# A change to a kernel

A Trainium2 kernel in raw Bass. Each change is traced through the code before it is run; then its result is given, and at the end why.

## The inputs

From the reference program:

~~~python
kernel_name = 'mk_gps_d1_gnn_r8_bff6d9'
~~~

The reference program's inputs, by name, type and shape:

~~~text
x: float32 [384, 1024]
src: int32 [12288]
dst: int32 [12288]
edge_type_5: int32 [12288]
L0_gnn_edge_type_weights: float32 [4]
L0_gnn_wq: float32 [1024, 1024]
L0_gnn_bq: float32 [1024]
L0_gnn_wk: float32 [1024, 1024]
L0_gnn_bk: float32 [1024]
L0_gnn_wv: float32 [1024, 1024]
L0_gnn_bv: float32 [1024]
L0_gnn_wiq: float32 [1024, 1024]
L0_gnn_biq: float32 [1024]
L0_gnn_wik: float32 [1024, 1024]
L0_gnn_bik: float32 [1024]
L0_gnn_wiv: float32 [1024, 1024]
L0_gnn_biv: float32 [1024]
L0_gnn_wo: float32 [1024, 1024]
L0_gnn_bo: float32 [1024]
L0_mix_Wq: float32 [1024, 1024]
L0_mix_bq: float32 [1024]
L0_mix_Wk: float32 [1024, 1024]
L0_mix_bk: float32 [1024]
L0_mix_Wv: float32 [1024, 1024]
L0_mix_bv: float32 [1024]
L0_mix_Wo: float32 [1024, 1024]
L0_mix_bo: float32 [1024]
L0_ffn_base_W: float32 [1024, 1024]
L0_ffn_base_b: float32 [1024]
L0_ffn_disc_mu: float32 [8, 1024]
L0_ffn_disc_sigma: float32 [8, 1024]
L0_ffn_down_W: float32 [8, 1024, 64]
L0_ffn_down_b: float32 [8, 64]
L0_ffn_up_W: float32 [8, 64, 1024]
L0_ffn_up_b: float32 [8, 1024]
L0_ffn_conv_W: float32 [8, 1024, 1024]
L0_ffn_conv_b: float32 [8, 1024]
~~~

## The kernel

This version passes the check below. Parts that the changes do not touch are left out, as marked.

~~~python
from contextlib import ExitStack
import concourse.bass as bass
from concourse import mybir
F32 = mybir.dt.float32
F32R = mybir.dt.float32r
I32 = mybir.dt.int32
U32 = mybir.dt.uint32
ALU = mybir.AluOpType
ACT = mybir.ActivationFunctionType
X = mybir.AxisListType.X
ds = bass.ds
P = 128
N = 384
D = 1024
NT = N // P
KB = D // P
HD = 64
HALF = 512
E = 12288
CH = E // P
CJ = 3
STEPS = CH // CJ
STREAMS = 4
DEEP = CH // STREAMS
QUARTERS = (1, 2, 3, 0)
DEAD = 262144.0
EXPERTS = 8
R = 64
EPS = 1e-5
SCALE = 1.0 / HD ** 0.5
ABSENT = -1e30
SLOTS = 3
WARM = 21
FILL = 4
FIRST = 32
QUAD = 32
NQ = P // QUAD
JOBS = 40
SPARE = 4
A_SLOTS = (0, 1, 2, SLOTS + SPARE - 1)
A_USES = [(A_SLOTS[a % 4], a // 4) for a in range(FIRST)]
A_BANKS = (0, 1, 6, 7)
DEPTH = len(A_SLOTS) - 1
def slot_use(r):
    return r % SLOTS, FIRST // 4 + r // SLOTS
V2_JOBS = ((0, 1, 2, 3), (5, 6, 7, 8))
K2_FIRST = 4
def pair_jobs(j):
    first = 9 + 4 * j
    if j == KB - 1:
        return None, first + 1, first, first + 2
    return first, first + 1, first + 2, first + 3
TAIL = [slot_use(JOBS + b) for b in range(23)]
SPARE_FIRST = (0, 0, 0, FIRST // 4)
C_USES = TAIL[:16]
E_USES = [(SLOTS + n, SPARE_FIRST[n]) for n in range(SPARE)] + TAIL[16:20]
V_USES = [(SLOTS + n, SPARE_FIRST[n] + 1) for n in range(SPARE)] + TAIL[20:23] + [(SLOTS, 2)]
BIAS_ROW = 96
def score_bank(h, t):
    return 1 if h and t == NT - 1 else 2 + 3 * h + t
V2_BANKS = ((2, 3, 4), (5, 6, 7))
C_BANKS = ((3, 4, 6), (0, 5, 2))
E_BANKS = ((3, 2, 6), (0, 4, 5))
V_BANKS = (1, 7)
LN_BANKS = ((6, 4, 2), (6, 4, 0))
C_ID, C_TRI, C_ONES, C_EIDX, C_ONE, C_ALL = 0, 128, 256, 384, 392, 520
def gps_layer(nc, x, out, weights, conv, down, upT, up_b, down_b, conv_b, disc, bias_cols,
              rows, edge_weights, edge_rows, edge_cols, consts):
    with ExitStack() as ctx:
        def sb(name, shape, dt):
            return ctx.enter_context(nc.sbuf_tensor(name, shape, dt))
        def sem(name):
            return ctx.enter_context(nc.semaphore(name))
        key_dram = nc.dram_tensor("key_dram", [CH, P], F32, kind="Internal").ap()
        turn_dram = [nc.dram_tensor(f"turn{h}", [P, NT * N], F32, kind="Internal").ap() for h in range(2)]
        tables = [nc.dram_tensor(f"table{g}", [N * N, 1], F32, kind="Internal").ap() for g in range(STREAMS)]
# ... lines 77 to 82 left out
        T2 = [sb(f"T2_{c}", [P, KB, N], F32R) for c in ("hi", "lo")]
        Q2 = sb("Q2", [P, KB, N], F32)
        V2 = sb("V2", [P, KB, N], F32)
        mask = sb("mask", [P, NT, N], F32)
        U = sb("U", [P, 6 * D], F32)
# ... lines 88 to 94 left out
        sq_q = U[:, 2304:2688]
        sq_k = U[:, 2688:3072]
        mix_v = U[:, 3072:3456]
# ... lines 98 to 104 left out
        feat = [T2[c][:, KB - 1, :] for c in range(2)]
# ... lines 106 to 113 left out
        ew_t = sb("ew_t", [P, 8], F32)
        v2f = V2[:].rearrange("p k n -> p (k n)")
        erow_i = v2f[0:CH, 0:2 * P].bitcast(I32)
        erow = v2f[0:CH, 2 * P:4 * P]
        ecol_i = v2f[:, 4 * P:4 * P + 3 * CH].bitcast(I32)
        v2_rows = v2f.rearrange("p (t d) -> p t d", t=NT)
        ecol = v2f[:, 1536:1536 + 3 * CH]
        ekey = v2f[:, 1824:1824 + CH]
        evalue = sb("evalue", [P, CH], F32)
        typed = [evalue[:]] + [v2f[:, 1024 + c * CH:1024 + (c + 1) * CH] for c in range(4)]
        dup = v2f[:, 1920:1920 + CH]
        where = sb("where", [P, CH], I32)
        stats = sb("stats", [P, NT, 2, 6], F32)
# ... lines 127 to 133 left out
        PS = ctx.enter_context(nc.psum_tensor("PS", [P, 8, HALF], F32))
# ... lines 135 to 203 left out
        vh_ready = sem("vh_ready")
        vs_ready = sem("vs_ready")
# ... lines 206 to 222 left out
        o_summed = sem("o_summed")
        oh_ready = sem("oh_ready")
        ol_ready = sem("ol_ready")
        sq_done = sem("sq_done")
        sq_summed = sem("sq_summed")
        feat_exp = sem("feat_exp")
        feat_hi = sem("feat_hi")
        feat_ready = sem("feat_ready")
        coeff_done = sem("coeff_done")
        mixv_ready = sem("mixv_ready")
        mix_ready = sem("mix_ready")
        mh_ready = sem("mh_ready")
        ml_ready = sem("ml_ready")
# ... lines 236 to 274 left out
        def _(sp):
            def load_weights(slot, use, src):
                sp.wait_ge(lo_ready[slot], use + 1)
                sp.dma_start(raw[slot][:], src).then_inc(w_in[slot], 16)
# ... lines 279 to 283 left out
            load_weights(*A_USES[1], weights[1])
            sp.dma_start(cst[:, C_TRI:C_ALL], consts[:, C_TRI:C_ALL]).then_inc(cst_in, 16)
            sp.dma_start(erow_i, edge_rows).then_inc(edges_in, 16)
            sp.dma_start(ecol_i, edge_cols).then_inc(edges_in, 16)
            sp.dma_start(bias[:], bias_cols).then_inc(const_in, 16)
            sp.dma_start(disc_in[:], disc).then_inc(const_in, 16)
            load_weights(*A_USES[2], weights[2])
# ... lines 291 to 304 left out
            def blocks_out(j, h):
                sp.wait_ge(block_ready, j * 6 + 3 * h + 3)
                if j:
                    sp.wait_ge(turned_in[h], 64 * j)
                sp.dma_start(turn_dram[h], blocks).then_inc(block_out, 16)
            def turned_back(j, h):
                sp.wait_ge(block_out, 16 * (2 * j + h + 1))
                if h and j:
                    sp.wait_ge(pT_ready, 2 * j)
                for c in range(NQ):
                    sp.dma_start(landing[h][c * QUAD:(c + 1) * QUAD, :].rearrange("j (a y) -> j a y", a=NQ),
                                 turn_dram[h].rearrange("(a j) (c y) -> c j a y", a=NQ, c=NQ)[c]
                                 ).then_inc(turned_in[h], 16)
# ... lines 318 to 326 left out
                load_weights(*slot_use(n + 2), weights[34 + n])
                turned_back(j, 1)
                load_weights(*slot_use(n + 3), weights[35 + n])
            for b in range(5, 16):
                load_weights(*C_USES[b], weights[72 + b])
                if b == 5:
                    sp.wait_ge(vs_ready, KB)
                if b == 7:
                    sp.wait_ge(score_read, KB * 6 + 1)
                if 5 <= b < 9:
                    load_weights(*E_USES[(b - 5)], weights[72 + 16 + (b - 5)])
            for e in range(4, 8):
                load_weights(*E_USES[e], weights[72 + 16 + e])
# ... lines 340 to 357 left out
        def _(pool):
            def split_lo(slot, use):
                pool.wait_ge(hi_ready[slot], use + 1)
                pool.tensor_tensor(w_lo[slot][:], raw[slot][:], w_hi[slot][:].bitcast(F32),
                                   ALU.subtract).then_inc(lo_ready[slot], 1)
            pool.dma_start(ew[:], edge_weights.partition_broadcast(P)).then_inc(ew_in, 16)
            given = [(lo_ready[s], 1) for s in range(SLOTS + SPARE)] + [
# ... lines 365 to 387 left out
                if g == 0:
                    pool.wait_ge(lo_ready[A_SLOTS[3]], FIRST // 4 + 1)
                pool.dma_start(into, tables[g].rearrange("(t p n) o -> p t (n o)", t=NT, p=P)).then_inc(
                    table_in[g - 1] if g else first_mask_in, 16)
            def mix_lo(j):
                pool.wait_ge(mh_ready, j + 1)
                pool.tensor_tensor(T2[1][:, j, :], mix_v, T2[0][:, j, :].bitcast(F32),
                                   ALU.subtract).then_inc(ml_ready, 1)
            def out_lo(j):
                pool.wait_ge(oh_ready, j + 1)
                high, low = (T0[c][:, j, :].rearrange("p (t a i) -> p a t i", t=NT, a=NQ) for c in range(2))
                pool.tensor_tensor(low, attn_o.rearrange("p (a t i) -> p a t i", t=NT, a=NQ), high.bitcast(F32),
                                   ALU.subtract).then_inc(ol_ready, 1)
            def values(j):
                mine = v2_rows[:, :, j * P:(j + 1) * P].rearrange("p t (h d) -> p t h d", h=2)
                pool.wait_ge(v_copied, 2 * NT)
                if j:
                    pool.wait_ge(pv_done, 2 * j)
                pool.tensor_copy(vs[:, :, :, 0:HD], mine).then_inc(vh_ready, 1)
                pool.wait_ge(vh_ready, j + 1)
                pool.tensor_tensor(vs[:, :, :, HD:P], mine, vs[:, :, :, 0:HD].bitcast(F32),
                                   ALU.subtract).then_inc(vs_ready, 1)
            for j in range(KB):
                if j:
                    pool.wait_ge(vs_ready, j)
                    mix_lo(j - 1)
                    pool.wait_ge(ml_ready, j)
                values(j)
                if j:
                    pool.wait_ge(vs_ready, j + 1)
                    out_lo(j - 1)
                    pool.wait_ge(ol_ready, j)
                if j == KB - 1:
                    pool.wait_ge(ql_ready, KB)
                    pool.dma_start(row_bo, rows[0:2, :].partition_broadcast(P)).then_inc(rows_in, 16)
            mix_lo(KB - 1)
            pool.wait_ge(ml_ready, KB)
            pool.wait_ge(pT_ready, KB * 2 - 1)
            pool.wait_ge(block_ready, KB * 6)
            pool.wait_ge(feat_ready, KB)
            pool.dma_start(x_rows, x.rearrange("(t p) d -> p t d", p=P)).then_inc(xr_in, 16)
            out_lo(KB - 1)
            pool.wait_ge(ol_ready, KB)
            pool.wait_ge(w_used[C_USES[15][0]], C_USES[15][1] + 2)
            pool.memset(t0l[:, 0:2 * D].bitcast(F32), 0.0).then_inc(aug_zero, 1)
            pool.wait_ge(aug_zero, 1)
# ... lines 434 to 446 left out
        def _(act):
            def split_hi(slot, use):
                act.wait_ge(w_in[slot], use * 16 + 16)
                act.wait_ge(w_used[slot], use + 1)
                act.activation(w_hi[slot][:], raw[slot][:], ACT.Copy).then_inc(hi_ready[slot], 1)
            def guess_rstd(n):
                t = n % NT
                act.wait_ge(var_ready, t + 3)
                act.activation(rstd[:, 1, t:t + 1], rstd[:, 0, t:t + 1], ACT.Sqrt).then_inc(rstd_guess, 1)
            def norm_rows(which, done):
                guess_rstd(NT * which)
                guess_rstd(NT * which + 1)
                act.wait_ge(rstd_ready, 2)
                act.activation(xn_rows[:, 1, :], x_rows[:, 1, :], ACT.Identity, scale=rstd[:, 2, 1:2],
                               bias=rstd[:, 3, 1:2]).then_inc(done, 1)
                guess_rstd(NT * which + 2)
            def turned(t, which=0):
                b = LN_BANKS[which][t]
                return PS[:, b:b + 2, :].rearrange("p b (k n) -> p (b k) n", k=4), slice(t * P, (t + 1) * P)
            for t in range(NT):
                act.dma_start(x_rows[:, t, HALF:D], x[t * P:(t + 1) * P, HALF:D]).then_inc(x_in[t][1], 16)
            act.dma_start(cst[:, 0:C_TRI], consts[:, 0:C_TRI]).then_inc(id_in, 16)
            act.wait_ge(warm_ready, 1)
            act.activation(tiny[:, 24:25], w_lo[2][:, 0:1].bitcast(F32), ACT.Sqrt)
# ... lines 471 to 477 left out
            for t in range(NT):
                act.wait_ge(xt_turned, t + 1)
                banks, r = turned(t)
                ks = slice(0, 4 if t == 2 else KB)
                act.activation(xT[0][:, ks, r], banks[:, ks, :], ACT.Copy).then_inc(xt_hi, 1)
                if t == 0:
                    split_hi(*A_USES[0])
# ... lines 485 to 507 left out
            def v2_out(half):
                slot, use = slot_use(V2_JOBS[half][3])
                for t in range(NT):
                    if half and t < NT - 1:
                        act.wait_ge(v_tile, t + 1)
                    else:
                        act.wait_ge(w_used[slot], use + 2)
                    act.activation(v2_rows[:, t, half * HALF:(half + 1) * HALF], PS[:, V2_BANKS[half][t], :],
                                   ACT.Copy).then_inc(v_copied, 1)
            def k2_hi(j, r):
                slot, use = slot_use(r)
                act.wait_ge(w_used[slot], use + 2)
                act.activation(k_part[0], PS[:, 0, 0:N], ACT.Identity,
                               bias=bias[:, 4 * KB + j:4 * KB + j + 1]).then_inc(kh_ready, 1)
            def q2_hi(j):
                if j:
                    act.wait_ge(score_done, 6 * j)
                act.activation(q_part[0][:], Q2[:, j, :], ACT.Copy).then_inc(qh_ready, 1)
            for r in range(9):
                if r < 8:
# ... lines 528 to 537 left out
            def turned_hi(j, h):
                act.wait_ge(turned_in[h], 64 * (j + 1))
                act.wait_ge(pv_done, 2 * j + h)
                act.activation(probT[0][:].rearrange("p m (a x) -> p a m x", a=NQ),
                               landing[h].rearrange("p (a m x) -> p a m x", a=NQ, m=NT),
                               ACT.Copy).then_inc(pT_hi, 1)
            def pair(j):
                rk, rq, rm, rv = pair_jobs(j)
                last = j == KB - 1
                ahead = [slot_use(9 + 4 * j + n) for n in range(1, 5)]
                def exps(h):
                    act.wait_ge(nmax_ready, j * 2 + (h + 1))
                    for t in range(NT):
                        act.activation(prob[:, h, t, :], prob[:, h, t, :], ACT.Exp, bias=nmax[:, h, t:t + 1],
                                       scale=SCALE, accum_out=ssum[:, h, t:t + 1]).then_inc(exp_done, 1)
                def normalise(h):
                    act.wait_ge(recip_done, j * 2 + (h + 1))
                    for t in range(NT):
                        act.activation(prob[:, h, t, :], prob[:, h, t, :], ACT.Copy,
                                       scale=rsum[:, h, t:t + 1]).then_inc(prob_ready, 1)
                def square(dst, bank, n, r):
                    slot, use = slot_use(r)
                    act.wait_ge(w_used[slot], use + 2)
                    act.activation(dst, PS[:, bank, 0:N], ACT.Square,
                                   bias=bias[:, n * KB + j:n * KB + j + 1]).then_inc(sq_done, 1)
                split_hi(*ahead[0])
                split_hi(*ahead[1])
                if not last:
                    q2_hi(j + 1)
                exps(0)
                exps(1)
                if last:
                    split_hi(*ahead[2])
                else:
                    k2_hi(j + 1, rk)
                normalise(0)
                if j:
                    pv_copy(j - 1, 0)
                    turned_hi(j - 1, 1)
                normalise(1)
                if j:
                    mix_hi(j - 1)
                    act.wait_ge(feat_ready, j)
                square(sq_q, 1, 6, rq)
                if not last:
                    split_hi(*ahead[2])
                square(sq_k, 0, 7, rm)
                if j:
                    pv_copy(j - 1, 1)
                act.wait_ge(sq_summed, j + 1)
                act.activation(sq_q, sq_q, ACT.Exp, scale=-0.5).then_inc(feat_exp, 1)
                act.wait_ge(feat_exp, j + 1)
                act.activation(feat[0], sq_q, ACT.Copy).then_inc(feat_hi, 1)
                split_hi(*ahead[3])
                turned_hi(j, 0)
                if j:
                    out_hi(j - 1)
                mix_value(j, rv)
            def mix_value(j, rv):
                slot, use = slot_use(rv)
                act.wait_ge(w_used[slot], use + 2)
                if j:
                    act.wait_ge(ml_ready, j)
                act.activation(mix_v, PS[:, 1, 0:N], ACT.Identity,
                               bias=bias[:, 8 * KB + j:8 * KB + j + 1]).then_inc(mixv_ready, 1)
            def pv_copy(j, h):
                act.wait_ge(pv_done, j * 2 + (h + 1))
                if j and h == 0:
                    act.wait_ge(ol_ready, j)
                rows_in_psum = slice(64 * (1 - h), 64 * (1 - h) + 64)
                act.activation(attn_o[64 * h:64 * h + 64, :], PS[rows_in_psum, 7, 0:N],
                               ACT.Copy).then_inc(pv_copied, 1)
            def mix_hi(j):
                act.wait_ge(mix_ready, j + 2)
                act.activation(T2[0][:, j, :], mix_v, ACT.Copy).then_inc(mh_ready, 1)
            def out_hi(j):
                act.wait_ge(o_summed, j * 2 + 3)
                act.activation(T0[0][:, j, :].rearrange("p (t a i) -> p a t i", t=NT, a=NQ),
                               attn_o.rearrange("p (a t i) -> p a t i", t=NT, a=NQ), ACT.Copy).then_inc(oh_ready, 1)
            for j in range(KB):
                pair(j)
            mix_hi(KB - 1)
            split_hi(*C_USES[2])
            split_hi(*C_USES[3])
            pv_copy(KB - 1, 0)
            turned_hi(KB - 1, 1)
            split_hi(*C_USES[4])
            pv_copy(KB - 1, 1)
            out_hi(KB - 1)
            def x2_high(t):
                act.wait_ge(x2_turned, t + 1)
                banks, r = turned(t, 1)
                act.activation(xT[0][:, :, r], banks, ACT.Copy).then_inc(x2_hi, 1)
            def x2_copy(t):
                act.wait_ge(x2_done, t + 1)
                banks, r = turned(t, 1)
                act.activation(xn_T[:, :, r], banks, ACT.Copy).then_inc(x2_copied, 1)
            act.wait_ge(pv_done, 2 * KB)
            for b in range(5, 16):
# ... lines 637 to 664 left out
            act.wait_ge(hdown_done, 1)
            act.activation(h_low[0:R, :], PS[R:2 * R, 7, 0:N], ACT.Copy).then_inc(hlow_ready, 1)
            split_hi(*V_USES[5])
            act.wait_ge(h_step, 2)
            act.activation(hT[0][0:R, :], h_sum[0:R, :], ACT.Copy).then_inc(hT_hi, 1)
            split_hi(*V_USES[6])
            split_hi(*V_USES[7])
            for half in range(2):
                slot, use = V_USES[4 * half + 3]
                act.wait_ge(w_used[slot], use + 2)
                act.activation(pc[0][0:BIAS_ROW, half * HALF:(half + 1) * HALF], PS[0:BIAS_ROW, V_BANKS[half], :],
                               ACT.Copy).then_inc(pc_hi, 1)
        @block.vector
        def _(dve):
            normed = [0]
            def step(ins):
                normed[0] += 1
                ins.then_inc(norm_step, 1)
                dve.wait_ge(norm_step, normed[0])
            def half_stats(t, c):
                dve.bn_stats(stats[:, t, c, :], x_rows[:, t, c * HALF:(c + 1) * HALF]).then_inc(norm_step, 1)
                normed[0] += 1
            def row_stats(t):
                dve.wait_ge(norm_step, normed[0])
                step(dve.bn_aggr(mv[:, t, :], stats[:, t, :, :].rearrange("p c s -> p (c s)")))
                dve.tensor_scalar(rstd[:, 0, t:t + 1], mv[:, t, 1:2], EPS, None, ALU.add).then_inc(var_ready, 1)
# ... lines 691 to 703 left out
            def turned(t, which=0):
                b = LN_BANKS[which][t]
                return PS[:, b:b + 2, :].rearrange("p b (k n) -> p (b k) n", k=4), slice(t * P, (t + 1) * P)
            dve.memset(w_lo[2][:, 0:P + HALF].bitcast(F32), 0.0).then_inc(warm_ready, 1)
            def first_stats(t):
                for c in range(2):
                    dve.wait_ge(x_in[t][c], 16)
                    half_stats(t, c)
            def first_var(ts):
                dve.wait_ge(norm_step, normed[0])
                for t in ts:
                    dve.bn_aggr(mv[:, t, :], stats[:, t, :, :].rearrange("p c s -> p (c s)")).then_inc(norm_step, 1)
                normed[0] += len(ts)
                dve.wait_ge(norm_step, normed[0])
                c = slice(ts[0], ts[-1] + 1)
                dve.tensor_scalar(rstd[:, 0, c], mv[:, c, 1], EPS, None, ALU.add).then_inc(var_ready, 1)
            def first_roots(ts, guess):
                c = slice(ts[0], ts[-1] + 1)
                v, y, z = (rstd[:, n, c] for n in range(3))
                dve.wait_ge(rstd_guess, guess)
                step(dve.reciprocal(y, y))
                step(dve.tensor_tensor(z, y, v, ALU.mult))
                step(dve.scalar_tensor_tensor(out=z, in0=z, scalar=-0.5, in1=y, op0=ALU.mult, op1=ALU.mult))
                step(dve.scalar_tensor_tensor(out=z, in0=z, scalar=1.5, in1=y, op0=ALU.add, op1=ALU.mult))
# ... lines 728 to 739 left out
            def split_weights(slot, use):
                dve.wait_ge(hi_ready[slot], use + 1)
                dve.tensor_tensor(w_lo[slot][:], raw[slot][:], w_hi[slot][:].bitcast(F32),
                                  ALU.subtract).then_inc(lo_ready[slot], 1)
# ... lines 744 to 810 left out
            def default_diagonal():
                dve.wait_ge(first_mask_in, 16)
                dve.wait_ge(id_in, 16)
                for t in range(NT):
                    dve.scalar_tensor_tensor(out=bare[:, t, :], in0=mask[:, t, t * P:(t + 1) * P], scalar=ABSENT,
                                             in1=ident, op0=ALU.is_equal, op1=ALU.mult).then_inc(diag_step, 1)
                dve.wait_ge(diag_step, NT)
                for t in range(NT):
                    dve.copy_predicated(mask[:, t, t * P:(t + 1) * P], bare[:, t, :].bitcast(U32),
                                        ew[:, 3:4].broadcast_to([P, P])).then_inc(diag_step, 1)
                dve.wait_ge(diag_step, 2 * NT)
            def merge_table(g):
                dve.wait_ge(table_in[g], 16)
                dve.tensor_scalar(present, later[g], ABSENT, None, ALU.not_equal).then_inc(mask_step, 1)
                dve.wait_ge(mask_step, 2 * g + 1)
                dve.copy_predicated(mask[:].rearrange("p t n -> p (t n)"),
                                    present.bitcast(U32).rearrange("p t n -> p (t n)"),
                                    later[g].rearrange("p t n -> p (t n)")).then_inc(mask_step, 1)
                dve.wait_ge(mask_step, 2 * g + 2)
# ... lines 830 to 842 left out
            def k2_lo(j):
                dve.wait_ge(kh_ready, j + 1)
                dve.scalar_tensor_tensor(out=k_part[1], in0=PS[:, 0, 0:N],
                                         scalar=bias[:, 4 * KB + j:4 * KB + j + 1], in1=k_part[0].bitcast(F32),
                                         op0=ALU.add, op1=ALU.subtract).then_inc(kl_ready, 1)
            def q2_lo(j):
                dve.wait_ge(qh_ready, j + 1)
                dve.tensor_tensor(q_part[1][:], Q2[:, j, :], q_part[0][:].bitcast(F32),
                                  ALU.subtract).then_inc(ql_ready, 1)
# ... lines 852 to 862 left out
            def pv_sum(j, h):
                r = slice(64 * h, 64 * h + 64)
                dve.wait_ge(pv_copied, j * 2 + (h + 1))
                dve.scalar_tensor_tensor(out=attn_o[r, :], in0=PS[r, 7, 0:N],
                                         scalar=bias[r, 5 * KB + j:5 * KB + j + 1], in1=attn_o[r, :],
                                         op0=ALU.add, op1=ALU.add).then_inc(o_summed, 1)
            def turned_lo(j, h):
                dve.wait_ge(pT_hi, 2 * j + h + 1)
                dve.tensor_tensor(probT[1][:].rearrange("p m (a x) -> p a m x", a=NQ),
                                  landing[h].rearrange("p (a m x) -> p a m x", a=NQ, m=NT),
                                  probT[0][:].rearrange("p m (a x) -> p a m x", a=NQ).bitcast(F32),
                                  ALU.subtract).then_inc(pT_ready, 1)
            def pair(j):
                last = j == KB - 1
                ahead = [slot_use(9 + 4 * j + n) for n in range(1, 5)]
                def softmax_in(h):
                    if j and h == 0:
                        dve.wait_ge(pT_ready, 2 * j - 1)
                    if j and h:
                        dve.wait_ge(block_ready, 6 * j)
                    for t in range(NT):
                        dve.wait_ge(score_done, j * 6 + (2 * t + h + 1))
                        dve.memset(tiny[:, 26 + 3 * h + t:27 + 3 * h + t], 0.0)
                        dve.tensor_tensor_reduce(prob[:, h, t, :], PS[:, score_bank(h, t), 0:N], mask[:, t, :], 1.0,
                                                 3.0 * ABSENT, ALU.add, ALU.max,
                                                 smax[:, h, t:t + 1]).then_inc(score_read, 1)
                    dve.wait_ge(score_read, j * 6 + (3 * h + 4))
                    dve.tensor_scalar(nmax[:, h, :], smax[:, h, :], -SCALE, None, ALU.mult).then_inc(nmax_ready, 1)
                def reciprocals(h):
                    dve.wait_ge(exp_done, j * 6 + (3 * h + 3))
                    dve.reciprocal(rsum[:, h, :], ssum[:, h, :]).then_inc(recip_done, 1)
                def turn_blocks(h):
                    dve.wait_ge(block_out, 16 * (2 * j + h))
                    for t in range(NT):
                        dve.wait_ge(prob_ready, j * 6 + 3 * h + t + 1)
                        dve.transpose(blocks.rearrange("p (c m t i) -> p t m c i", c=NQ, m=NT, t=NT)[:, t],
                                      prob[:, h, t, :].rearrange("p (m c i) -> p m c i", m=NT, c=NQ)
                                      ).then_inc(block_ready, 1)
                softmax_in(0)
                softmax_in(1)
                split_weights(*ahead[0])
                split_weights(*ahead[1])
                reciprocals(0)
                reciprocals(1)
                if last:
                    split_weights(*ahead[2])
                else:
                    q2_lo(j + 1)
                    k2_lo(j + 1)
                turn_blocks(0)
                if j:
                    pv_sum(j - 1, 0)
                    turned_lo(j - 1, 1)
                turn_blocks(1)
                if not last:
                    split_weights(*ahead[2])
                dve.wait_ge(sq_done, 2 * j + 2)
                dve.tensor_tensor(sq_q, sq_q, sq_k, ALU.add).then_inc(sq_summed, 1)
                if j:
                    pv_sum(j - 1, 1)
                dve.wait_ge(feat_hi, j + 1)
                dve.tensor_tensor(feat[1], sq_q, feat[0].bitcast(F32), ALU.subtract).then_inc(feat_ready, 1)
                split_weights(*ahead[3])
                turned_lo(j, 0)
                dve.wait_ge(coeff_done, j + 1)
                dve.wait_ge(mixv_ready, j + 2)
                dve.tensor_tensor(mix_v, PS[:, 0, 0:N], mix_v, ALU.mult).then_inc(mix_ready, 1)
            for j in range(KB):
                pair(j)
            split_weights(*C_USES[2])
            split_weights(*C_USES[3])
            pv_sum(KB - 1, 0)
            turned_lo(KB - 1, 1)
            split_weights(*C_USES[4])
            pv_sum(KB - 1, 1)
            def add_rows(r):
                if r:
                    dve.wait_ge(res_ready, r * NT)
                for t in range(NT):
                    dve.tensor_tensor(x_rows[:, t, :], x_rows[:, t, :], row_bo[:, r, :], ALU.add).then_inc(res_ready, 1)
            def add_sums(half, t):
                c = slice(half * HALF, (half + 1) * HALF)
                if half and t < NT - 1:
                    dve.wait_ge(c_done, t + 1)
                else:
                    slot, use = C_USES[8 * half + 7]
                    dve.wait_ge(w_used[slot], use + 2)
                dve.tensor_tensor(x_rows[:, t, c], PS[:, C_BANKS[half][t], :], x_rows[:, t, c],
                                  ALU.add).then_inc(x2_ready, 1)
            def x2_low(t):
                dve.wait_ge(x2_hi, t + 1)
                banks, r = turned(t, 1)
                dve.tensor_tensor(xT[1][:, :, r], banks, xT[0][:, :, r].bitcast(F32),
                                  ALU.subtract).then_inc(x2_done, 1)
            for b in range(5, 16):
                split_weights(*C_USES[b])
# ... lines 959 to 993 left out
            def lstep(ins):
                ls[0] += 1
                ins.then_inc(loss_step, 1)
                dve.wait_ge(loss_step, ls[0])
# ... lines 998 to 1027 left out
            def split_p(half):
                c = slice(half * HALF, (half + 1) * HALF)
                dve.wait_ge(pc_hi, half + 1)
                dve.tensor_tensor(pc[1][0:BIAS_ROW, c], PS[0:BIAS_ROW, V_BANKS[half], :],
                                  pc[0][0:BIAS_ROW, c].bitcast(F32), ALU.subtract).then_inc(pc_ready, 1)
# ... lines 1033 to 1054 left out
            def final_rows(half):
                c = slice(half * HALF, (half + 1) * HALF)
                for t in range(NT):
                    dve.wait_ge(y_done, half * NT + t + 1)
                    dve.tensor_tensor(x_rows[:, t, c], PS[:, E_BANKS[half][t], :], x_rows[:, t, c],
                                      ALU.add).then_inc(y_ready, 1)
# ... lines 1061 to 1063 left out
        def _(pe):
            def turn(t, turned, which=0, halves=False):
                for k in range(KB):
                    last = pe.transpose(PS[:, LN_BANKS[which][t] + k // 4, (k % 4) * P:(k % 4 + 1) * P],
                                        xn_rows[:, t, k * P:(k + 1) * P], ident)
                    if halves and k == 3:
                        last.then_inc(turned, 1)
                last.then_inc(turned, 1)
            def column_job(slot, use, src, bank):
                o = PS[:, bank, 0:N]
                pe.wait_ge(hi_ready[slot], use + 1)
                for part in range(2):
                    for k in range(KB):
                        pe.matmul(o, w_hi[slot][:, k * P:(k + 1) * P], src[part][:, k, :],
                                  start=(k == 0 and part == 0), stop=False)
                pe.wait_ge(lo_ready[slot], use + 2)
                for k in range(KB):
                    wl = w_lo[slot][:, k * P:(k + 1) * P]
                    last = pe.matmul(o, wl, src[0][:, k, :], start=False, stop=(k == KB - 1))
                last.then_inc(w_used[slot], 1)
            def rows_of(bank, src, weights_in, part, slot, kp, k2, t, start, stop):
                return pe.matmul(bank, src[part][:, 2 * kp + k2, t * P:(t + 1) * P],
                                 weights_in[slot][:, k2 * HALF:(k2 + 1) * HALF], start=start, stop=stop)
            def row_block(slot, use, src, banks, kp, first, final=False):
                pe.wait_ge(hi_ready[slot], use + 1)
                for part in range(2):
                    for k2 in range(2):
                        for t in range(NT):
                            rows_of(banks[t], src, w_hi, part, slot, kp, k2, t,
                                    first and part == 0 and k2 == 0, False)
                pe.wait_ge(lo_ready[slot], use + 2)
                for k2 in range(2):
                    for t in range(NT):
                        last = rows_of(banks[t], src, w_lo, 0, slot, kp, k2, t, False, final and k2 == 1)
                last.then_inc(w_used[slot], 1)
# ... lines 1099 to 1126 left out
            def first_part(r, ks):
                for k in ks:
                    pe.matmul(PS[:, A_BANKS[0], r], w_hi[A_SLOTS[0]][:, k * P:(k + 1) * P],
                              xT[0][:, k, r], start=(r.start == 0 and k == 0), stop=False)
            def whole_part(a, wide, part, start, stop):
                for k in range(KB):
                    last = pe.matmul(PS[:, A_BANKS[a], 0:N], wide[A_SLOTS[a]][:, k * P:(k + 1) * P],
                                     xT[part][:, k, :], start=(start and k == 0), stop=(stop and k == KB - 1))
                return last
# ... lines 1136 to 1171 left out
            def scores(j):
                pe.wait_ge(ql_ready, j + 1)
                pe.wait_ge(kl_ready, j + 1)
                for t in range(NT):
                    if j == 0:
                        pe.wait_ge(v_copied, NT + t + 1)
                    if t == NT - 1:
                        pe.wait_ge(mixv_ready, j + 1)
                    for n, (qc, kc) in enumerate(((0, 0), (1, 0), (0, 1))):
                        for h in range(2):
# ... lines 1182 to 1186 left out
            def pv(j, h):
                pe.wait_ge(pT_ready, j * 2 + (h + 1))
                pe.wait_ge(vs_ready, j + 1)
                pe.wait_ge(o_summed, j * 2 + (h + 1))
                for m in range(NT):
                    for part in range(2):
                        last = pe.matmul(PS[:, 7, 0:N], vs[:, m, h, :], probT[part][:, m, :],
                                         start=(m == 0 and part == 0), stop=(m == NT - 1 and part == 1))
                last.then_inc(pv_done, 1)
            def coefficients(j):
                pe.wait_ge(feat_hi, j + 1)
                pe.matmul(PS[:, 0, 0:N], head_ones[:], feat[0], start=True, stop=False)
                pe.wait_ge(feat_ready, j + 1)
                pe.matmul(PS[:, 0, 0:N], head_ones[:], feat[1], start=False, stop=True).then_inc(coeff_done, 1)
            pe.wait_ge(aprep, 3)
            for j in range(KB):
                rk, rq, rm, rv = pair_jobs(j)
                last_pair = j == KB - 1
                scores(j)
                if j:
                    pv(j - 1, 0)
                if last_pair:
                    pe.wait_ge(mix_ready, j + 1)
                    column_job(*slot_use(rm), xT, 0)
                    pe.wait_ge(score_read, j * 6 + 7)
                    column_job(*slot_use(rq), xT, 1)
                    pe.wait_ge(ml_ready, 2)
                    row_block(*C_USES[0], T2, [PS[:, b, :] for b in C_BANKS[0]], 0, True)
                else:
                    pe.wait_ge(mix_ready, j + 1)
                    column_job(*slot_use(rk), T1, 0)
                    pe.wait_ge(score_read, j * 6 + 7)
                    column_job(*slot_use(rq), xT, 1)
                    pe.wait_ge(kl_ready, j + 2)
                    column_job(*slot_use(rm), xT, 0)
                if j:
                    pv(j - 1, 1)
                pe.wait_ge(sq_done, 2 * j + 1)
                column_job(*slot_use(rv), xT, 1)
                pe.wait_ge(sq_done, 2 * j + 2)
                coefficients(j)
            for half in range(2):
                banks = [PS[:, b, :] for b in C_BANKS[half]]
                uses = C_USES[8 * half:8 * half + 8]
                for b in range(half == 0, 5 if half else 8):
                    pe.wait_ge(ol_ready if b >= 4 else ml_ready, 2 * (b % 4) + 2)
                    row_block(*uses[b], T2 if b < 4 else T0, banks, b % 4, b == 0, b == 7)
                    if half == 0 and b in (1, 2):
# ... lines 1235 to 1264 left out
            def y_sums(half):
                c = slice(half * HALF, (half + 1) * HALF)
                pe.wait_ge(pc_ready, half + 1)
                for t in range(NT):
                    r = slice(t * P, (t + 1) * P)
                    o = PS[:, E_BANKS[half][t], :]
                    pe.matmul(o, hT[0][:, r], pc[0][:, c], start=False, stop=False)
                    pe.matmul(o, hT[1][:, r], pc[0][:, c], start=False, stop=False)
                    pe.matmul(o, hT[0][:, r], pc[1][:, c], start=False, stop=True).then_inc(y_done, 1)
            def x_down():
                pe.wait_ge(down_ready, 1)
                for k in range(KB):
                    for part in range(2):
                        last = pe.matmul(PS[:, 7, 0:N], wd[:, k, :], xT[part][:, k, :],
                                         start=(k == 0 and part == 0), stop=(k == KB - 1 and part == 1))
                last.then_inc(hdown_done, 1)
# ... lines 1281 to 1300 left out
            y_sums(1)
def columns(w):
    return w.reshape(KB, P, KB, P).transpose(2, 1, 0, 3).reshape(KB, P, D)
def halves(w):
    return w.reshape(4, 2, P, 2, HALF).transpose(3, 0, 2, 1, 4).reshape(8, P, D)
def kernel(**inputs):
    import numpy as np
    import concourse.bacc as bacc
    from concourse.bass_utils import run_bass_kernel_spmd
    a = {k.replace("L0_", ""): np.asarray(v) for k, v in inputs.items()}
    first = [columns(a["gnn_" + n].T) for n in ("wq", "wk", "wv", "wiq")]
    v2, k2 = halves(a["gnn_wiv"].T), columns(a["gnn_wik"].T)
    mixer = [columns(a["mix_" + n]) for n in ("Wq", "Wk", "Wv")]
    pairs = [v2[0:4], k2[0:1], v2[4:8]]
    for j in range(KB - 1):
        pairs += [k2[j + 1:j + 2]] + [m[j:j + 1] for m in mixer]
    pairs += [mixer[n][KB - 1:KB] for n in (1, 0, 2)]
    wo, mo = halves(a["gnn_wo"].T), halves(a["mix_Wo"])
    outs = [mo[0:4], wo[0:4], mo[4:8], wo[4:8]]
    weights = np.concatenate(first + pairs + outs + [halves(a["ffn_base_W"].T)])
    conv = np.concatenate([halves(a["ffn_conv_W"][e].T) for e in range(EXPERTS)])
    names = ["gnn_bq", "gnn_bk", "gnn_bv", "gnn_biq", "gnn_bik", "gnn_biv", "mix_bq", "mix_bk", "mix_bv"]
    disc = np.stack([a["ffn_disc_mu"], a["ffn_disc_sigma"]]).reshape(2, EXPERTS, KB, P)
    edges = [e.reshape(STREAMS, DEEP, P)[list(QUARTERS)].transpose(1, 0, 2).reshape(CH, P)
             for e in (a["src"], a["dst"], a["edge_type_5"])]
    lane = np.arange(P)
    consts = np.zeros((P, C_ALL), np.float32)
    consts[:, C_ID:C_ID + P] = np.eye(P)
    consts[:, C_TRI:C_TRI + P] = lane[None, :] > lane[:, None]
    consts[:, C_ONES:C_ONES + P] = lane[None, :] // HD == lane[:, None] // HD
    consts[:, C_EIDX:C_EIDX + EXPERTS] = np.arange(EXPERTS)
    consts[:, C_ONE:C_ONE + P] = 1.0
    arrays = {
        "x": a["x"],
        "weights": weights,
        "conv": conv,
        "down": a["ffn_down_W"].reshape(EXPERTS, KB, P, R).transpose(0, 2, 1, 3),
        "upT": a["ffn_up_W"].reshape(EXPERTS, R, KB, P).transpose(0, 3, 2, 1),
        "up_b": a["ffn_up_b"].reshape(EXPERTS, KB, P).transpose(0, 2, 1),
        "down_b": a["ffn_down_b"].reshape(EXPERTS, R, 1),
        "conv_b": a["ffn_conv_b"],
        "disc": disc.transpose(3, 0, 1, 2),
        "bias_cols": np.concatenate([a[n].reshape(KB, P) for n in names]).T,
        "rows": np.stack([a["gnn_bo"], a["mix_bo"], a["ffn_base_b"]]),
        "edge_weights": a["gnn_edge_type_weights"],
        "edge_rows": np.concatenate(edges[:2], axis=1),
        "edge_cols": np.concatenate([e.T for e in edges], axis=1),
        "consts": consts,
    }
    arrays = {k: np.ascontiguousarray(v) for k, v in arrays.items()}
    nc = bacc.Bacc("TRN2", target_bir_lowering=False, num_devices=1)
    args = {k: nc.dram_tensor(k, v.shape, mybir.dt.from_np(v.dtype), kind="ExternalInput").ap()
            for k, v in arrays.items()}
    out = nc.dram_tensor("out", (N, D), F32, kind="ExternalOutput").ap()
# ... lines 1355 to 1358 left out
~~~

## The check

Each version is built for the chip and then run in the instruction-level simulator with its race detector on. The run must end, and the outputs must be finite and agree with the reference within bounds. A version can fail by a data race, a semaphore race, a deadlock, NaN or inf, wrong values, a read of memory that it has not written, or a refusal by the build. The simulator fills memory that was never written with NaN and refuses most reads of bytes that still belong to an earlier tile.

## Change 1, to the kernel above

~~~diff
--- before.py
+++ after.py
@@ -41,10 +41,14 @@
 A_USES = [(A_SLOTS[a % 4], a // 4) for a in range(FIRST)]
 A_BANKS = (0, 1, 6, 7)
 DEPTH = len(A_SLOTS) - 1
+def adds(j):
+    return j - j // GROUP
 def slot_use(r):
     return r % SLOTS, FIRST // 4 + r // SLOTS
 V2_JOBS = ((0, 1, 2, 3), (5, 6, 7, 8))
 K2_FIRST = 4
+GROUP = 4
+SHARE = HD // GROUP
 def pair_jobs(j):
     first = 9 + 4 * j
     if j == KB - 1:
@@ -117,6 +121,10 @@
         erow = v2f[0:CH, 2 * P:4 * P]
         ecol_i = v2f[:, 4 * P:4 * P + 3 * CH].bitcast(I32)
         v2_rows = v2f.rearrange("p (t d) -> p t d", t=NT)
+        feat_sum = v2_rows[:, :, 0:P]
+        rows_of_three = "p (t n) -> p t n"
+        def raw_value(j):
+            return v2_rows[:, :, j * P:(j + 1) * P] if j else mix_v.rearrange(rows_of_three, t=NT)
         ecol = v2f[:, 1536:1536 + 3 * CH]
         ekey = v2f[:, 1824:1824 + CH]
         evalue = sb("evalue", [P, CH], F32)
@@ -226,6 +234,7 @@
         sq_done = sem("sq_done")
         sq_summed = sem("sq_summed")
         feat_exp = sem("feat_exp")
+        feat_added = sem("feat_added")
         feat_hi = sem("feat_hi")
         feat_ready = sem("feat_ready")
         coeff_done = sem("coeff_done")
@@ -330,7 +339,7 @@
             for b in range(5, 16):
                 load_weights(*C_USES[b], weights[72 + b])
                 if b == 5:
-                    sp.wait_ge(vs_ready, KB)
+                    sp.wait_ge(ml_ready, KB)
                 if b == 7:
                     sp.wait_ge(score_read, KB * 6 + 1)
                 if 5 <= b < 9:
@@ -391,7 +400,8 @@
                     table_in[g - 1] if g else first_mask_in, 16)
             def mix_lo(j):
                 pool.wait_ge(mh_ready, j + 1)
-                pool.tensor_tensor(T2[1][:, j, :], mix_v, T2[0][:, j, :].bitcast(F32),
+                high, low = (T2[c][:, j, :].rearrange(rows_of_three, t=NT) for c in range(2))
+                pool.tensor_tensor(low, raw_value(j), high.bitcast(F32),
                                    ALU.subtract).then_inc(ml_ready, 1)
             def out_lo(j):
                 pool.wait_ge(oh_ready, j + 1)
@@ -408,10 +418,10 @@
                 pool.tensor_tensor(vs[:, :, :, HD:P], mine, vs[:, :, :, 0:HD].bitcast(F32),
                                    ALU.subtract).then_inc(vs_ready, 1)
             for j in range(KB):
-                if j:
+                if j >= GROUP:
                     pool.wait_ge(vs_ready, j)
-                    mix_lo(j - 1)
-                    pool.wait_ge(ml_ready, j)
+                    mix_lo(j - GROUP)
+                    pool.wait_ge(ml_ready, j - GROUP + 1)
                 values(j)
                 if j:
                     pool.wait_ge(vs_ready, j + 1)
@@ -420,11 +430,12 @@
                 if j == KB - 1:
                     pool.wait_ge(ql_ready, KB)
                     pool.dma_start(row_bo, rows[0:2, :].partition_broadcast(P)).then_inc(rows_in, 16)
-            mix_lo(KB - 1)
-            pool.wait_ge(ml_ready, KB)
+            for j in range(KB - GROUP, KB):
+                mix_lo(j)
+                pool.wait_ge(ml_ready, j + 1)
             pool.wait_ge(pT_ready, KB * 2 - 1)
             pool.wait_ge(block_ready, KB * 6)
-            pool.wait_ge(feat_ready, KB)
+            pool.wait_ge(feat_ready, KB // GROUP)
             pool.dma_start(x_rows, x.rearrange("(t p) d -> p t d", p=P)).then_inc(xr_in, 16)
             out_lo(KB - 1)
             pool.wait_ge(ol_ready, KB)
@@ -575,9 +586,12 @@
                     pv_copy(j - 1, 0)
                     turned_hi(j - 1, 1)
                 normalise(1)
+                if j >= GROUP:
+                    mix_hi(j - GROUP)
                 if j:
-                    mix_hi(j - 1)
-                    act.wait_ge(feat_ready, j)
+                    act.wait_ge(feat_exp, j)
+                if j > 1:
+                    act.wait_ge(feat_added, adds(j - 1))
                 square(sq_q, 1, 6, rq)
                 if not last:
                     split_hi(*ahead[2])
@@ -585,10 +599,16 @@
                 if j:
                     pv_copy(j - 1, 1)
                 act.wait_ge(sq_summed, j + 1)
-                act.activation(sq_q, sq_q, ACT.Exp, scale=-0.5).then_inc(feat_exp, 1)
-                act.wait_ge(feat_exp, j + 1)
-                act.activation(feat[0], sq_q, ACT.Copy).then_inc(feat_hi, 1)
+                if j == 0:
+                    act.wait_ge(vs_ready, 1)
+                if j == GROUP:
+                    act.wait_ge(feat_ready, 1)
+                act.activation(sq_q.rearrange(rows_of_three, t=NT) if j % GROUP else feat_sum,
+                               sq_q.rearrange(rows_of_three, t=NT), ACT.Exp, scale=-0.5).then_inc(feat_exp, 1)
                 split_hi(*ahead[3])
+                if j % GROUP == GROUP - 1:
+                    act.wait_ge(feat_added, adds(j))
+                    act.activation(feat[0].rearrange(rows_of_three, t=NT), feat_sum, ACT.Copy).then_inc(feat_hi, 1)
                 turned_hi(j, 0)
                 if j:
                     out_hi(j - 1)
@@ -596,9 +616,8 @@
             def mix_value(j, rv):
                 slot, use = slot_use(rv)
                 act.wait_ge(w_used[slot], use + 2)
-                if j:
-                    act.wait_ge(ml_ready, j)
-                act.activation(mix_v, PS[:, 1, 0:N], ACT.Identity,
+                act.wait_ge(vs_ready, j + 1)
+                act.activation(raw_value(j), PS[:, 1, 0:N].rearrange(rows_of_three, t=NT), ACT.Identity,
                                bias=bias[:, 8 * KB + j:8 * KB + j + 1]).then_inc(mixv_ready, 1)
             def pv_copy(j, h):
                 act.wait_ge(pv_done, j * 2 + (h + 1))
@@ -609,18 +628,22 @@
                                ACT.Copy).then_inc(pv_copied, 1)
             def mix_hi(j):
                 act.wait_ge(mix_ready, j + 2)
-                act.activation(T2[0][:, j, :], mix_v, ACT.Copy).then_inc(mh_ready, 1)
+                act.activation(T2[0][:, j, :].rearrange(rows_of_three, t=NT), raw_value(j),
+                               ACT.Copy).then_inc(mh_ready, 1)
             def out_hi(j):
                 act.wait_ge(o_summed, j * 2 + 3)
                 act.activation(T0[0][:, j, :].rearrange("p (t a i) -> p a t i", t=NT, a=NQ),
                                attn_o.rearrange("p (a t i) -> p a t i", t=NT, a=NQ), ACT.Copy).then_inc(oh_ready, 1)
             for j in range(KB):
                 pair(j)
-            mix_hi(KB - 1)
+            mix_hi(KB - 4)
+            mix_hi(KB - 3)
             split_hi(*C_USES[2])
             split_hi(*C_USES[3])
             pv_copy(KB - 1, 0)
             turned_hi(KB - 1, 1)
+            mix_hi(KB - 2)
+            mix_hi(KB - 1)
             split_hi(*C_USES[4])
             pv_copy(KB - 1, 1)
             out_hi(KB - 1)
@@ -920,13 +943,24 @@
                 dve.tensor_tensor(sq_q, sq_q, sq_k, ALU.add).then_inc(sq_summed, 1)
                 if j:
                     pv_sum(j - 1, 1)
-                dve.wait_ge(feat_hi, j + 1)
-                dve.tensor_tensor(feat[1], sq_q, feat[0].bitcast(F32), ALU.subtract).then_inc(feat_ready, 1)
+                if j % GROUP:
+                    dve.wait_ge(feat_exp, j + 1)
+                    if adds(j) > 1:
+                        dve.wait_ge(feat_added, adds(j) - 1)
+                    dve.tensor_tensor(feat_sum, feat_sum, sq_q.rearrange(rows_of_three, t=NT),
+                                      ALU.add).then_inc(feat_added, 1)
                 split_weights(*ahead[3])
+                if j % GROUP == GROUP - 1:
+                    dve.wait_ge(feat_hi, j // GROUP + 1)
+                    high, low = (f.rearrange(rows_of_three, t=NT) for f in feat)
+                    dve.tensor_tensor(low, feat_sum, high.bitcast(F32), ALU.subtract).then_inc(feat_ready, 1)
                 turned_lo(j, 0)
-                dve.wait_ge(coeff_done, j + 1)
-                dve.wait_ge(mixv_ready, j + 2)
-                dve.tensor_tensor(mix_v, PS[:, 0, 0:N], mix_v, ALU.mult).then_inc(mix_ready, 1)
+                if j % GROUP == GROUP - 1:
+                    dve.wait_ge(coeff_done, j // GROUP + 1)
+                    dve.wait_ge(mixv_ready, j + 2)
+                    for i in range(j - GROUP + 1, j + 1):
+                        dve.tensor_tensor(raw_value(i), PS[:, 0, 0:N].rearrange(rows_of_three, t=NT), raw_value(i),
+                                          ALU.mult).then_inc(mix_ready, 1)
             for j in range(KB):
                 pair(j)
             split_weights(*C_USES[2])
@@ -1194,9 +1228,9 @@
                                          start=(m == 0 and part == 0), stop=(m == NT - 1 and part == 1))
                 last.then_inc(pv_done, 1)
             def coefficients(j):
-                pe.wait_ge(feat_hi, j + 1)
+                pe.wait_ge(feat_hi, j // GROUP + 1)
                 pe.matmul(PS[:, 0, 0:N], head_ones[:], feat[0], start=True, stop=False)
-                pe.wait_ge(feat_ready, j + 1)
+                pe.wait_ge(feat_ready, j // GROUP + 1)
                 pe.matmul(PS[:, 0, 0:N], head_ones[:], feat[1], start=False, stop=True).then_inc(coeff_done, 1)
             pe.wait_ge(aprep, 3)
             for j in range(KB):
@@ -1206,14 +1240,17 @@
                 if j:
                     pv(j - 1, 0)
                 if last_pair:
-                    pe.wait_ge(mix_ready, j + 1)
+                    pe.wait_ge(sq_done, 2 * j)
                     column_job(*slot_use(rm), xT, 0)
                     pe.wait_ge(score_read, j * 6 + 7)
                     column_job(*slot_use(rq), xT, 1)
                     pe.wait_ge(ml_ready, 2)
                     row_block(*C_USES[0], T2, [PS[:, b, :] for b in C_BANKS[0]], 0, True)
                 else:
-                    pe.wait_ge(mix_ready, j + 1)
+                    if j % GROUP == 0:
+                        pe.wait_ge(mix_ready, j + 1)
+                    else:
+                        pe.wait_ge(sq_done, 2 * j)
                     column_job(*slot_use(rk), T1, 0)
                     pe.wait_ge(score_read, j * 6 + 7)
                     column_job(*slot_use(rq), xT, 1)
@@ -1223,8 +1260,9 @@
                     pv(j - 1, 1)
                 pe.wait_ge(sq_done, 2 * j + 1)
                 column_job(*slot_use(rv), xT, 1)
-                pe.wait_ge(sq_done, 2 * j + 2)
-                coefficients(j)
+                if j % GROUP == GROUP - 1:
+                    pe.wait_ge(sq_done, 2 * j + 2)
+                    coefficients(j)
             for half in range(2):
                 banks = [PS[:, b, :] for b in C_BANKS[half]]
                 uses = C_USES[8 * half:8 * half + 8]
@@ -1310,12 +1348,15 @@
     a = {k.replace("L0_", ""): np.asarray(v) for k, v in inputs.items()}
     first = [columns(a["gnn_" + n].T) for n in ("wq", "wk", "wv", "wiq")]
     v2, k2 = halves(a["gnn_wiv"].T), columns(a["gnn_wik"].T)
-    mixer = [columns(a["mix_" + n]) for n in ("Wq", "Wk", "Wv")]
+    lane = np.arange(P)
+    turned = np.concatenate([(2 * GROUP * (j // GROUP) + lane // SHARE) * HD + SHARE * (j % GROUP) + lane % SHARE
+                             for j in range(KB)])
+    mixer = [columns(a["mix_" + n][:, turned]) for n in ("Wq", "Wk", "Wv")]
     pairs = [v2[0:4], k2[0:1], v2[4:8]]
     for j in range(KB - 1):
         pairs += [k2[j + 1:j + 2]] + [m[j:j + 1] for m in mixer]
     pairs += [mixer[n][KB - 1:KB] for n in (1, 0, 2)]
-    wo, mo = halves(a["gnn_wo"].T), halves(a["mix_Wo"])
+    wo, mo = halves(a["gnn_wo"].T), halves(a["mix_Wo"][turned])
     outs = [mo[0:4], wo[0:4], mo[4:8], wo[4:8]]
     weights = np.concatenate(first + pairs + outs + [halves(a["ffn_base_W"].T)])
     conv = np.concatenate([halves(a["ffn_conv_W"][e].T) for e in range(EXPERTS)])
@@ -1323,11 +1364,10 @@
     disc = np.stack([a["ffn_disc_mu"], a["ffn_disc_sigma"]]).reshape(2, EXPERTS, KB, P)
     edges = [e.reshape(STREAMS, DEEP, P)[list(QUARTERS)].transpose(1, 0, 2).reshape(CH, P)
              for e in (a["src"], a["dst"], a["edge_type_5"])]
-    lane = np.arange(P)
     consts = np.zeros((P, C_ALL), np.float32)
     consts[:, C_ID:C_ID + P] = np.eye(P)
     consts[:, C_TRI:C_TRI + P] = lane[None, :] > lane[:, None]
-    consts[:, C_ONES:C_ONES + P] = lane[None, :] // HD == lane[:, None] // HD
+    consts[:, C_ONES:C_ONES + P] = lane[None, :] // SHARE == lane[:, None] // SHARE
     consts[:, C_EIDX:C_EIDX + EXPERTS] = np.arange(EXPERTS)
     consts[:, C_ONE:C_ONE + P] = 1.0
     arrays = {
@@ -1340,7 +1380,8 @@
         "down_b": a["ffn_down_b"].reshape(EXPERTS, R, 1),
         "conv_b": a["ffn_conv_b"],
         "disc": disc.transpose(3, 0, 1, 2),
-        "bias_cols": np.concatenate([a[n].reshape(KB, P) for n in names]).T,
+        "bias_cols": np.concatenate([(a[n][turned] if n.startswith("mix") else a[n]).reshape(KB, P)
+                                     for n in names]).T,
         "rows": np.stack([a["gnn_bo"], a["mix_bo"], a["ffn_base_b"]]),
         "edge_weights": a["gnn_edge_type_weights"],
         "edge_rows": np.concatenate(edges[:2], axis=1),
~~~

### Trace

1. Hunks in order.
   - `adds`, `GROUP = 4`, `SHARE = 16` are added at module level.
   - `feat_sum` and `raw_value(j)` are views of V2 or `mix_v`.
   - Semaphore `feat_added` is added.
   - SP's `vs_ready, KB` becomes `ml_ready, KB` before the E loads.
   - Pool `mix_lo` runs four pairs late, and `feat_ready` counts to 2.
   - ScalarE: `mix_hi` is delayed, Exp goes to `feat_sum` or in place, `feat[0]` is copied once a group, `mix_value` goes to `raw_value(j)`, and the tail is reordered.
   - VectorE: adds into `feat_sum`, with four multiplies at j = 3 and 7.
   - TensorE: `coefficients` at j = 3 and 7; new guards on bank 0.
   - Host: permuted mixer weights, biases and Wo rows; 16-wide ones blocks.

2. Is `GROUP` used before it exists? `adds` reads it when called, after the module has loaded. `adds` over j = 0..7 gives 0,1,2,3,3,4,5,6. VectorE increments `feat_added` where `j % GROUP`, at 1,2,3,5,6,7, so the totals match.

3. Is the permutation sound? `turned` at lane p of block j gives head 8*(j//4) + p//16 and dim 16*(j%4) + p%16. Every head's 64 dims sit in one 16-lane strip across four blocks. Adding four feature tiles and then multiplying by 16-wide ones gives the head sum, placed on the same partitions for each block of the group. Wq, Wk and Wv columns, mixer biases (entries 6 to 8 of `names`) and `mix_Wo[turned]` rows all move alike. The construction of `head_ones` is left out; its name and `C_ONES` fit this use.

4. Do `feat_sum` and `raw_value` overwrite V2 rows still needed? `values(j)` reads columns j*128 to (j+1)*128 and ends with `vs_ready` j+1. `mix_value(j)` now has `act.wait_ge(vs_ready, j + 1)` before writing those columns. `feat_sum` is columns 0:128, guarded by `vs_ready, 1` at j = 0; `raw_value(0)` is `mix_v` instead. No two live tiles share columns.

5. `sq_q` and `feat_sum` hazards. At j = 0 Exp reads `sq_q` and writes `feat_sum`. At j = 1 the square waits for `feat_exp` 1. At j = 2 it waits for `feat_exp` 2 and `feat_added` 1, so VectorE has finished reading. VectorE's add at j = 1 waits for `feat_exp` 2, which follows the first Exp.
   At j = 3 the copy into `feat[0]` waits for `feat_added` 3. At j = 4 Exp rewrites `feat_sum` after `feat_ready` 1, which is VectorE's low part and itself waits for `feat_hi` 1. At j = 5 the square waits for `feat_exp` 5 and `feat_added` 3; once summed, the j = 4 tile was read only by Exp. At j = 7 the copy waits for 6. All closed.

6. Does the second `feat[0]` write race with TensorE's first read? VectorE waits for `coeff_done` 1 at j = 3 before later `feat_added` increments; ScalarE waits for 6 before the copy. At the end, `feat` is `T2[c][:, 7, :]`, which `mix_hi(7)` overwrites after `mix_ready` 9; those increments follow `coeff_done` 2. `mix_lo(7)` follows `mh_ready`. Ordered.

7. Bank 0. `column_job(rk)` in pair j overwrites the product of `rm` from pair j-1, read by the second square. For j = 1,2,3,5,6,7 it waits for `sq_done` 2*j, exactly both squares of pair j-1. For j = 4 it waits for `mix_ready` 5. The old waits (`j + 1` before pair j and `j + 2` in `mix_hi`) imply an earlier increment to 1; with four multiplies that is 5, so all VectorE reads of the coefficients are done. `coefficients(3)` and `(7)` wait for `sq_done` 8 and 16. The Trainium skill's PSUM page requires engines to be kept apart by bank and quadrant; these waits do that. Bank 1 stays held by `sq_done, 2 * j + 1` and `mixv_ready, j + 1`.

8. Can VectorE stall at j = 3? It waits for `feat_hi` 1 after `split_weights(*ahead[3])`. ScalarE does `split_hi(*ahead[3])` before the copy, and `feat_added` 3 precedes that split on VectorE. Then `turned_lo(3, 0)` releases probT, and `coeff_done` 1 needs job rv, whose splits are earlier. `mixv_ready` 5 needs `mix_value(3)`: `out_hi(2)` needs `o_summed` 7, already issued by VectorE; `vs_ready` 4 needs `pv_done` 6, which precedes rv on TensorE. No cycle.

9. Pool against ScalarE at j = 4..7. Pool runs `mix_lo(j-4)` before `values(j)`, needing `mh_ready` j-3 from `mix_hi(j-4)` in ScalarE's pair j, placed before `mix_value(j)`. At j = 4 `mix_hi(0)` wants `mix_ready` 2, and at j = 7 `mix_hi(3)` wants 5; 5 is present since pair 3. No loop.

10. The tail is the likeliest deadlock. TensorE in pair 7 needs `ml_ready` 2 for C 0, produced in pairs 4 and 5. C 1 needs `ml_ready` 4, produced in pair 7. ScalarE then runs `mix_hi(4)` and `mix_hi(5)` (`mix_ready` 6 and 7; pair 7 reaches 9), allowing `ml_ready` 6 for C 2.
    `turned_hi(7, 1)` needs `pv_done` 15. The body after `if half == 0 and b in (1, 2)` is left out; that a `pv` of the last pair sits there fits `pv_done` reaching 16. With the first after C 1, `turned_hi` proceeds. The second, after C 2, needs `ml_ready` 6, already supplied. C 3 needs 8, supplied by `mix_hi(6)` and `(7)` after `turned_hi`. C 2 to C 4 splits wait on C 0 or C 1 or rv only, not C 3. Closed on the printed lines.

11. SP at b = 5 waits for `ml_ready` 8 after loading C 5. Job numbers put C 2 to C 4 in the pair loop's loads (`slot_use(n + 3)`, ending at job 44), so nothing needed for `ml_ready` 8 sits behind the wait. It also protects V2 from E loads, since the last reader of `raw_value` is `mix_lo(7)`.

12. Pool's `x_rows` load may cover `sq_q` (its definition is left out). It waits for `feat_ready` 2, which follows `feat_added` 6, the last `sq_q` read. `row_bo` waits for `ql_ready`, pointing to Q2, not V2; its line is hidden.

13. Legality. The views `p (t n) -> p t n` have shape [128, 3, 128] on both sides with partitions in dim 0. Multiplies take one PSUM input; Pool touches only SBUF. T2 outputs remain float32r, and the V2 views fp32. No SBUF growth.

14. No fault was found. The riskiest access is `mix_value` and Exp writing into V2 while Pool still uses it; `act.wait_ge(vs_ready, j + 1)` and SP's `ml_ready, KB` close it. Remaining doubt is in hidden lines that reuse V2. The forecast is a pass.

Verdict before the run: it passes the check (chance of passing: 83 in 100).

### Result

The version passed the check. It also gave the right result on a Trainium2 chip.

## Why change 1 passed

A near version failed with a data race:

~~~text
RaceCondition: Single-core race (core 0)
WRITE(V2) without proper synchronization with prior op READ(V2) which is Pool instruction #137, but this WRITE is only synchronized with Pool instructions through #29.
Prior Instruction I-1148 :  PL TensorTensor wait:S[vh_ready]>=1 out=[dt.float32r@vs_set+64:[[768, 128], [128, 6], [1, 64]]] in=[dt.float32@V2_set:[[3072, 128], [1024, 3], [1, 128]], dt.float32@vs_set:[[768, 128], [128, 6], [1, 64]]] op=AluOpType.subtract  update:S[vs_ready]++1
[cut]
~~~

From that version to this one:

~~~diff
--- before.py
+++ after.py
@@ -436,5 +436,5 @@
             pool.wait_ge(pT_ready, KB * 2 - 1)
             pool.wait_ge(block_ready, KB * 6)
-            pool.wait_ge(feat_ready, KB)
+            pool.wait_ge(feat_ready, KB // GROUP)
             pool.dma_start(x_rows, x.rearrange("(t p) d -> p t d", p=P)).then_inc(xr_in, 16)
             out_lo(KB - 1)
@@ -600,6 +600,8 @@
                     pv_copy(j - 1, 1)
                 act.wait_ge(sq_summed, j + 1)
-                if j and j % GROUP == 0:
-                    act.wait_ge(coeff_done, j // GROUP)
+                if j == 0:
+                    act.wait_ge(vs_ready, 1)
+                if j == GROUP:
+                    act.wait_ge(feat_ready, 1)
                 act.activation(sq_q.rearrange(rows_of_three, t=NT) if j % GROUP else feat_sum,
                                sq_q.rearrange(rows_of_three, t=NT), ACT.Exp, scale=-0.5).then_inc(feat_exp, 1)
~~~

The easiest break is pair 0. The change moves the feature sum into V2 as `feat_sum = v2_rows[:, :, 0:P]`, and `values(0)` on Pool reads the same columns twice, the second time in the subtract that increments `vs_ready`. ScalarE's first Exp writes `feat_sum` when `j % GROUP` is 0. `act.wait_ge(vs_ready, 1)` under `if j == 0` puts it after that subtract.

The near version had only `if j and j % GROUP == 0: act.wait_ge(coeff_done, j // GROUP)`, which skips j = 0. Its message names the read: Pool I-1148, waiting for `vh_ready` 1, V2 input `[1024, 3], [1, 128]` with no offset, update `vs_ready`. That is the second operation of `values(0)`. The writer is not named in the part shown. The repair puts `act.wait_ge(vs_ready, 1)` directly before the first Exp, which writes these columns, and it is the only differing line that adds a wait on `vs_ready`. So the writer is that Exp, synchronized with Pool only through #29 while the read is #137. The other differing Pool line, `feat_ready, KB`, would have waited for 8 where the count ends at 2; the message does not report that second fault. The rule, from the message, is that a write needs ordering after an earlier read on another engine. The Trainium skill agrees that engines run in parallel and meet only through semaphores.

At j = 4 the new wait is `feat_ready` 1, the end of VectorE's last read of `feat_sum` in the first group. The near version's `coeff_done` 1 already implied it, because `coefficients` waits for `feat_ready` first. The old kernel kept the Exp in `sq_q`, outside V2.

The trace in hindsight. The forecast was right. Step 4 decided it: it names `vs_ready, 1` at j = 0, the wait the near version lacked.

Step 14: "`act.wait_ge(vs_ready, j + 1)` and SP's `ml_ready, KB` close it" is false for the Exp. In pair 0 the Exp is issued before `mix_value(0)`, so only `vs_ready, 1` guards it.

Step 7: "`column_job(rk)` in pair j" is false at j = 7, where `rk` is None and the first bank 0 job is `rm`; its wait, `sq_done` 14, is right.

Steps 10, 11 and 12 rested on left-out lines (the last pair's `pv` calls, the value of `n`, the homes of `x_rows` and `row_bo`). The passing run settles these for the simulator, and the chip result was correct.

To carry over. When a change moves an accumulator into a buffer whose earlier contents another engine still reads, check the first trip of the loop separately: a guard conditioned on `j and ...` leaves trip 0 unordered, and a wait placed later on the writing engine does not cover it.
